# A change to a kernel

A Trainium2 kernel in raw Bass. Each change is traced through the code before it is run; then its result is given, and at the end why.

## The inputs

From the reference program:

~~~python
kernel_name = 'mk_gnn_resnorm_d4_gnn_r8_887f20'
~~~

The reference program's inputs, by name, type and shape:

~~~text
x: float32 [1250, 1024]
src: int32 [21250]
dst: int32 [21250]
L0_gnn_qmask: float32 [50, 60, 2]
L0_gnn_W1: float32 [1024, 512]
L0_gnn_b1: float32 [512]
L0_gnn_gate_w: float32 [4, 1024, 1]
L0_gnn_gate_b: float32 [4, 1]
L1_gnn_W_self0: float32 [1024, 1024]
L1_gnn_W_neigh0: float32 [1024, 1024]
L1_gnn_b0: float32 [1024]
L1_gnn_W_self1: float32 [1024, 1024]
L1_gnn_W_neigh1: float32 [1024, 1024]
L1_gnn_b1: float32 [1024]
L2_gnn_W: float32 [1024, 1024]
L2_gnn_a: float32 [1, 2048]
L3_gnn_W: float32 [1024, 1024]
L3_gnn_b: float32 [1024]
~~~

## The kernel

This version passes the check below. Parts that the changes do not touch are left out, as marked.

~~~python
import numpy as np
import concourse.bass as bass
from concourse import mybir
from contextlib import ExitStack
from dataclasses import dataclass
from itertools import accumulate
N, D, E = 1250, 1024, 21250
T = 125
NT = N // T
NC = E // T
HW = 512
PER = E // N
# ... lines 13 to 19 left out
BLOCK = [(T * b + u, T * b + w) for b in range(NT) for u, w in CUTS]
NB = len(BLOCK)
KEYS = 42 * NT
WIN = [(max(0, (T * c - MARGIN) // PER), min(N - 1, (T * c + T - 1 + MARGIN) // PER)) for c in range(NC)]
SPAN = [[b for b in range(NB) if BLOCK[b][0] <= hi and lo < BLOCK[b][1]] for lo, hi in WIN]
C_FIRST = [min(c for c in range(NC) if b in SPAN[c]) for b in range(NB)]
C_LAST = [max(c for c in range(NC) if b in SPAN[c]) for b in range(NB)]
# ... lines 27 to 39 left out
class Waiter:
    def __init__(self, eng):
        self.eng, self.seen = eng, {}
    def wait_ge(self, sem, v):
        if v > self.seen.get(id(sem), 0):
            self.eng.wait_ge(sem, v)
            self.seen[id(sem)] = v
# ... lines 47 to 168 left out
def banks():
    idle, had, held, bank, before = list(range(6)), [None] * 6, {}, {}, {}
    for j, job in enumerate(JOBS):
        if job.kind == "x1":
            b = 4 + j % 2
            bank[j], before[j], had[b] = b, had[b], j
            continue
        b = idle.pop(0)
        bank[j], before[j] = b, had[b]
        had[b] = j
        if job.kind in ("mean", "self"):
# ... lines 180 to 182 left out
            else:
                idle += [bank[other], b] if JOBS[other].kind == "mean" else [b, bank[other]]
                had[bank[other]] = had[b] = j
        else:
            idle.append(b)
    return bank, before
BANK, BEFORE = banks()
PARTNER = {}
for _j, _job in enumerate(JOBS):
    if _job.second:
        PARTNER[_j] = next(i for i, o in enumerate(JOBS) if o.kind in ("mean", "self") and o.kind != _job.kind
                           and (o.d, o.half, o.layer) == (_job.d, _job.half, _job.layer))
W2_AT = {}
for _j, _job in enumerate(JOBS):
    if _job.layer == 1 and _job.half == 0 and (_job.kind == "self" or (_job.kind == "z" and _job.d > 3)):
        W2_AT[_j] = len(W2_AT)
def r_uses():
    of, by, n = {}, {}, 0
    for j, job in enumerate(JOBS):
        many = (0, 2, 1, 1)[job.layer] if job.kind == "gate" else \
            1 if (job.layer == 2 and job.second) or job.kind in ("att", "kept", "loop") or j in W2_AT else 0
        of[j] = list(range(n, n + many))
        for i in of[j]:
            by[i] = j
        n += many
# ... lines 208 to 218 stand in the diff
        if j and finishes(j - 1) == 1:
            amid[j - 1] = (len(all_), 6)
            all_.append(6)
        if j in ROWS:
            what = ["rows"]
        elif job.kind == "gate" and job.layer < 3:
            what = ["row"]
        elif job.layer == 1 and job.second:
            what = ["h"]
        elif job.layer == 2 and job.second and job.half == 0 and job.d < 4:
            what = ["wc"]
        elif f in (0, 1, 2):
# ... lines 231 to 233 left out
        of[j] = []
        g = 0
        for w in what:
            b = 6 + job.d % 2 if w in ("row", "rows", "wc") else 6 + g % 2
            g += w not in ("row", "rows", "wc")
            of[j].append((len(all_), w, b))
            all_.append(b)
    return of, all_, amid
GROUPS, GROUP_BANK, AMID = tail_groups()
AMID_AT = {j + 4: j for j in AMID}
# ... lines 244 to 246 left out
STORES = [j for j in range(NJ) if any(w not in ("row", "rows", "wc") for _, w, _ in GROUPS[j])]
WC_GROUPS = [i for j in range(NJ) for i, w, _ in GROUPS[j] if w == "wc"]
STORE = {j: i for i, j in enumerate(STORES)}
def gnn_program(nc, xT, x, es, ed, win, W1, b1, gw, gb, Ws0, Wn0, b0, Ws1, Wn1, bb1, W2, a2, W3, b3, out):
    f32, fr, bf, f16 = mybir.dt.float32, mybir.dt.float32r, mybir.dt.bfloat16, mybir.dt.float16
    i16, i32 = mybir.dt.int16, mybir.dt.int32
    ALU, ACT = mybir.AluOpType, mybir.ActivationFunctionType
    AXX = mybir.AxisListType.X
# ... lines 255 to 257 left out
    a_d = dram("a_d", (NT, 128, NT * T), i16)
    at_d = dram("at_d", (NT, 128, NT * T), i16)
# ... lines 260 to 273 left out
    with ctx:
        def sb(name, shape, dt, c=None):
            return (c or ctx).enter_context(nc.sbuf_tensor(name, shape, dt))
        def sem(name):
            return ctx.enter_context(nc.semaphore(name))
        te, ve, ac, po, sy = nc.tensor, nc.vector, nc.scalar, nc.gpsimd, nc.sync
# ... lines 280 to 283 left out
        xh = [sb(f"xh{i}", [128, 8, T], fr) for i in range(2)]
        XL = [sb(f"xl{i}", [128, 2 * HW], fr) for i in range(2)]
        xl = [t[:, 0:8 * T].rearrange("p (k n) -> p k n", k=8) for t in XL]
        ident = sb("ident", [128, 128], f32)
# ... lines 288 to 294 stand in the diff
        sm = sb("sm", [128, 16], f32)
        flags = sb("flags", [1, 2], i32)
        WC = sb("WC", [128, 2, 8], f32)
# ... lines 298 to 303 left out
        bank = [ctx.enter_context(nc.psum_tensor(f"bank{i}", [128, HW], f32)) for i in range(8)]
# ... lines 305 to 310 left out
        GSF = sb("GSF", [128, D], bf)
# ... lines 312 to 316 left out
        ArF = [sb(f"Ar{i}", [128, NT, T], i16) for i in range(2)]
        Ar = [t[0:T, :, :] for t in ArF]
        PB = sb("PB", [T, NT, T], f32)
        ca = ExitStack()
        ei = sb("ei", [T, 2, NC], i32, ca)
        ef = sb("ef", [T, 2, NC], f32, ca)
        wn_ = sb("wn_", [T, 3, NC], i16, ca)
        wt = sb("wt", [T, 2, NC], f32, ca)
        hi, lo, key, kb = (sb(n, [T, NC], f32, ca) for n in ("hi", "lo", "key", "kb"))
        lo16 = sb("lo16", [T, NC, 2], f16, ca)
        iot = sb("iot", [T, KEYS], f16, ca)
# ... lines 328 to 337 stand in the diff
        RF = [sb(f"R{i}", [128, HW], f32) for i in range(4)]
        UF = [sb(f"U{i}", [128, HW], f32) for i in range(2)]
        R, U = [r[0:T, :] for r in RF], [u[0:T, :] for u in UF]
# ... lines 341 to 350 left out
        d_edge, d_gb, d_b = sem("d_edge"), sem("d_gb"), sem("d_b")
        d_stage = [sem(f"d_stage{i}") for i in range(12)]
        d_xs = [sem(f"d_xs{i}") for i in range(2)]
        d_ar = [sem(f"d_ar{i}") for i in range(2)]
        d_t = [sem(f"d_t{i}") for i in range(2)]
        d_m = [sem(f"d_m{i}") for i in range(3)]
        d_r = [sem(f"d_r{i}") for i in range(4)]
        d_gw = [sem(f"d_gw{i}") for i in range(2)]
        d_yl = [sem(f"d_yl{i}") for i in range(2)]
# ... lines 360 to 365 stand in the diff
        d_or = [sem(f"d_or{i}") for i in range(2)]
# ... lines 367 to 373 stand in the diff
        s_mm, s_ms, s_tt, s_te = (sem(n) for n in ("s_mm", "s_ms", "s_tt", "s_te"))
        s_zh, s_zl, s_g, s_post, s_pq = (sem(n) for n in ("s_zh", "s_zl", "s_g", "s_post", "s_pq"))
        s_xr = sem("s_xr")
        s_xo, s_relu, s_rs, s_elu, s_w2, s_wc = (sem(n) for n in ("s_xo", "s_relu", "s_rs", "s_elu", "s_w2", "s_wc"))
        s_row, s_q, s_pu = (sem(n) for n in ("s_row", "s_q", "s_pu"))
        s_own = {n: sem(f"s_own_{n}") for n in ("v", "a", "p")}
        gS, gP = sem("gS"), sem("gP")
        own = {"v": 0, "a": 0, "p": 0}
        def chain(e, ins):
            own[e] += 1
            ins.then_inc(s_own[e], 1)
# ... lines 385 to 394 left out
        def r_release(q, i):
# ... lines 396 to 400 left out
            elif JOBS[j].kind == "gate" and JOBS[j].layer < 3:
                q.wait_ge(s_pu, NT * (JOBS[j].layer - 1) + JOBS[j].d + 1)
            elif finishes(j) == 3:
                for i in range(2):
                    q.wait_ge(d_or[i], 16 * (JOBS[j].d + 1))
            elif finishes(j) is not None:
                q.wait_ge(s_xo, FI[j] + 1)
            else:
                q.wait_ge(s_post, PI[j] + 1)
        def r_landed(q, i):
# ... lines 411 to 418 stand in the diff
        def row_group(k, d):
            if k:
                return GROUPS[J0[k - 1] + d][0][0]
            return ROW_GROUP if d < 4 else GROUPS[next(j for j in ROWS if d in ROWS[j])][0][0]
# ... lines 423 to 430 left out
        def bank_free(q, j):
# ... lines 432 to 436 left out
            elif JOBS[o].kind == "z":
# ... lines 438 to 442 left out
        def stage_free(q, g):
# ... lines 444 to 451 left out
            elif staging(g) > 9:
                for d in range(NT - 2, NT):
                    q.wait_ge(s_tt, GROUPS[fin_of(0, d)][-1][0] + 1)
# ... lines 455 to 457 left out
        def stage_count(g):
            return sum(staging(i) == staging(g) for i in range(g + 1))
        def fin_of(layer, d):
            return next(j for j in FJ if finishes(j) == layer and JOBS[j].d == d)
        def h_of(f, d):
            return next(j for j, job in enumerate(JOBS) if job.layer == 1 and job.second and (job.half, job.d) == (f, d))
        def u_free(q, j):
# ... lines 465 to 469 left out
            for o in prev[-2:]:
                if JOBS[o].layer == 1 and (o != prev[-1] or JOBS[j].layer != 1):
                    q.wait_ge(s_tt, GROUPS[o][-1][0] + 1)
                q.wait_ge(s_post, PI[o] + 1)
        def sync_program(_):
            q = Waiter(sy)
            def stage(g):
                h, k = divmod(g, 8)
                stage_free(q, g)
                sy.dma_start(STG[staging(g)], WHALF[h][k * 128:(k + 1) * 128, :]).then_inc(d_stage[staging(g)], 16)
# ... lines 480 to 494 left out
            def load_r(i, src):
                r_release(q, i - 4)
                sy.dma_start(RF[i % 4][:], src).then_inc(d_r[i % 4], 16)
            def load(j):
                job = JOBS[j]
                if job.kind in ("x1", "z", "self"):
# ... lines 501 to 511 left out
                    sy.dma_start(xs[i % 2][:], src.rearrange("p (k n) -> p k n", k=8)).then_inc(d_xs[i % 2], 16)
# ... lines 513 to 522 left out
                if job.kind == "kept":
                    t_release(q, T_BEFORE[j])
                    m_stored(q, ATT[job.d])
                    sy.dma_start(TF[t_slot(j)][:], m_d[job.d]).then_inc(d_t[t_slot(j)], 16)
                    return
                i = AI[j]
                if i < NT:
                    q.wait_ge(d_a[i % 2], 16 * (i // 2 + 1))
# ... lines 531 to 542 left out
                sy.dma_start(ArF[i % 2][:], src).then_inc(d_ar[i % 2], 16)
            def store_left(d):
                q.wait_ge(s_pu, d + 1)
                q.wait_ge(d_ul[d % 2], 16 * (d // 2))
                sy.dma_start(ul_d[d], UF[d % 2][:]).then_inc(d_ul[d % 2], 16)
            def late(j):
                job = JOBS[j]
                if j == LAST_GATE + 2:
                    q.wait_ge(s_post, PI[J0[3]])
                    for i in range(2):
                        sy.dma_start(GW[:, i, :], a2[0:1, i * D:(i + 1) * D].partition_broadcast(128)
                                     .rearrange("p o c -> p (o c)")).then_inc(d_gw[i], 16)
                if j in W2_AT:
# ... lines 556 to 558 left out
                    sy.dma_start(RF[i % 4][:], W2[k * 128:(k + 1) * 128, h * HW:(h + 1) * HW]).then_inc(d_r[i % 4], 16)
                    return
                if j + 2 < NJ and JOBS[j + 2].kind == "att":
                    o = j + 2
                    q.wait_ge(s_mul, e_done(o))
                    sy.dma_start(m_d[JOBS[o].d], T3[t_slot(o)]).then_inc(d_m[JOBS[o].d % 3], 16)
# ... lines 565 to 571 left out
                elif job.kind == "gate" and job.layer == 2:
# ... lines 573 to 575 left out
                elif job.kind == "gate" and job.layer == 3:
                    q.wait_ge(d_ul[d % 2], 16 * (d // 2 + 1))
                    load_r(R_OF[j][0], ul_d[d])
                elif R_OF[j]:
# ... lines 580 to 582 left out
            def result(j):
# ... lines 584 to 588 left out
                sy.dma_start(o[0:120, :], r[0:120, :]).then_inc(d_or[0], 16)
                sy.dma_start(o[120:T, :], r[120:T, :]).then_inc(d_or[1], 16)
            def store_x1(d):
                q.wait_ge(s_g, d + 1)
# ... lines 593 to 604 stand in the diff
            for g in range(8):
                stage(g)
            load(1)
            sy.dma_start(GB[:], gb.rearrange("k o -> o k").partition_broadcast(128).rearrange("p o k -> p (o k)")) \
                .then_inc(d_gb, 16)
            load_bias(b1, None)
            load_gate(0)
            load_gate(1)
            for b in range(NT):
# ... lines 614 to 622 stand in the diff
                if j == J0[3]:
                    build_over(q)
                if j < NJ:
                    late(j)
# ... lines 627 to 638 left out
        def tensor_program(_):
            q = Waiter(te)
            big = {}
            def x_part(j, k, upper=True):
                job, i = JOBS[j], XI[j]
                o = bank[BANK[j]][0:T, :]
# ... lines 645 to 652 left out
                if upper:
                    te.matmul(o, xh[i % 2][:, k, :], wh[s][:], start=(k == 0), stop=False)
                te.matmul(o, xh[i % 2][:, k, :], wl[s][:], start=False, stop=False)
                m = te.matmul(o, xl[i % 2][:, k, :], wh[s][:], start=False, stop=(k == 7))
                if k == 7:
                    m.then_inc(s_mm, 1)
            def x0_upper(k):
                q.wait_ge(s_xh, 1)
                q.wait_ge(s_wh, k + 1)
                te.matmul(bank[BANK[0]][0:T, :], xh[0][:, k, :], wh[k][:], start=(k == 0), stop=False)
# ... lines 663 to 667 left out
            def attention_row(j):
                if j not in AMID_AT:
                    return
                o = AMID_AT[j]
                i, b = AMID[o]
                d = JOBS[o].d
                q.wait_ge(s_te, same_bank_before(i) + 1)
# ... lines 675 to 689 stand in the diff
                for n, d in enumerate(which):
                    m = te.transpose(bank[b][0:T, n * T:(n + 1) * T], PQ[0][0][:, d:d + 1].to_broadcast([T, T]),
                                     ident[0:T, 0:T])
# ... lines 693 to 699 stand in the diff
                if b >= 4 and not stop:
                    q.wait_ge(s_ev, b - 3)
                return te.matmul(bank[b % 4][0:T, 0:w], zz[0:T, 0:T], zz[0:T, 0:w], start=not stop, stop=stop)
            def chunk(c):
# ... lines 704 to 706 left out
                for b in SPAN[c]:
                    if c == C_FIRST[b] and b >= 4:
                        q.wait_ge(s_ev, b - 3)
                    u, w = max(lo_, BLOCK[b][0]), min(hi_ + 1, BLOCK[b][1])
                    m = te.matmul(bank[b % 4][0:T, NT * (u - BLOCK[b][0]):NT * (w - BLOCK[b][0])],
                                  oL[c // BATCH % 2][:, c % BATCH, 0:T], oK[c % RING][:, NT * (u - lo_):NT * (w - lo_)],
                                  start=(c == C_FIRST[b]), stop=(c == C_LAST[b]), skip_group_check=True)
                m.then_inc(s_ch, 1)
            def build():
# ... lines 716 to 718 left out
                te.matmul(bank[7][0:1, 0:1], sm[0:T, 1:2], ones[0:T, 0:1], start=True, stop=True).then_inc(s_row, 1)
                q.wait_ge(s_flag, 2)
                v = te.value_load(flags[0:1, 0:1], min_val=0, max_val=T)
                before = dict(q.seen)
                with te.If(v < 1):
                    for c in range(NC):
                        chunk(c)
                        if c in X0_AT:
                            x0_upper(X0_AT.index(c))
# ... lines 728 to 737 stand in the diff
                with te.Else():
                    te.sem_inc(gP, 1)
                    for t in range(NT):
                        for b in range(3 * t, 3 * t + 3):
                            zeroed(b, False)
                            w = NT * (BLOCK[b][1] - BLOCK[b][0])
                            with te.Fori(0, NC) as c:
                                te.wait_ge(gS, 2)
                                te.sem_clear(gS)
# ... lines 747 to 755 stand in the diff
                            x_product(t)
                q.seen = {k: min(n, after.get(k, 0)) for k, n in q.seen.items()}
# ... lines 758 to 764 stand in the diff
                job, i = JOBS[j], MI[j] % 3
                o = bank[BANK[j]][0:T, :]
                z = NT * z_generation(job)
                bank_free(q, j)
                full = job.kind in ("gate", "att", "kept")
                order = LAST_ORDER if j == LAST_GATE else range(NT)
                for n, s in enumerate(order):
# ... lines 772 to 776 left out
                    te.matmul(o, Mh[i][:, s, :], zh, start=(n == 0), stop=False)
                    if full:
                        te.matmul(o, Mh[i][:, s, :], zl, start=False, stop=False)
                        q.wait_ge(s_ml, part)
                        m = te.matmul(o, Ml[i][:, s, :], zh, start=False, stop=(n == NT - 1))
                    else:
                        if s == NT - 1:
                            q.wait_ge(s_ml, part)
                            with te.If(big["v"] > 0):
                                for r in range(NT):
                                    te.matmul(o, Ml[i][:, r, :], z_tile(z + r)[0], start=False, stop=False)
                        m = te.matmul(o, Mh[i][:, s, :], zl, start=False, stop=(s == NT - 1))
# ... lines 789 to 791 left out
                        attention_row(j)
                m.then_inc(s_mm, 1)
            def row_sums(j):
                d = JOBS[j].d
# ... lines 796 to 802 stand in the diff
                m.then_inc(s_row, 1)
            def tail(j):
                job = JOBS[j]
                f = finishes(j)
                n = 0
                for i, what, b in GROUPS[j]:
                    prev = same_bank_before(i)
                    if prev is not None:
                        q.wait_ge(s_te, prev + 1)
# ... lines 812 to 817 left out
                    if what == "row":
                        q.wait_ge(s_post, PI[j] + 1)
                        col = PQ[(job.layer + 1) % 2][0]
                        te.transpose(bank[b][0:T, 0:T], col[:, job.d:job.d + 1].to_broadcast([T, T]), ident[0:T, 0:T]) \
                            .then_inc(s_tt, 1)
                        continue
                    if what == "wc":
                        q.wait_ge(s_wc, 1)
                        a, g = divmod(job.d, 2)
                        for k in range(4):
                            m = te.transpose(bank[b][:, k * 128:(k + 1) * 128],
                                             WC[:, a, 4 * g + k:4 * g + k + 1].to_broadcast([128, 128]), ident[:, :])
                        m.then_inc(s_tt, 1)
# ... lines 831 to 837 left out
                    for k in range(4):
                        m = te.transpose(bank[b][:, k * T:(k + 1) * T], src[:, (4 * n + k) * 128:(4 * n + k + 1) * 128],
                                         ident[0:T, 0:T])
                    n += 1
                    m.then_inc(s_tt, 1)
            build()
            for j in range(NT - 1, NJ + 3):
                if j == J0[0]:
                    q.wait_ge(s_ev, NB)
# ... lines 847 to 855 left out
                if j == J0[0]:
                    q.wait_ge(s_flag, 3)
                    q.wait_ge(s_g, NT)
                    te.matmul(bank[5][0:1, 0:1], sm[0:T, 3:4], ones[0:T, 0:1], start=True, stop=True).then_inc(s_row, 1)
# ... lines 860 to 862 left out
        def scalar_program(_):
            q = Waiter(ac)
            def slab(g):
# ... lines 866 to 871 left out
                ac.copy(wh[g % NSLOT][:], STG[staging(g)]).then_inc(s_wh, 1)
            def first(j):
                job = JOBS[j]
                if job.kind in ("x1", "z", "self"):
# ... lines 876 to 879 left out
                    ac.copy(xh[i % 2][:], xs[i % 2][:]).then_inc(s_xh, 1)
# ... lines 881 to 896 left out
                ac.copy(Mh[i % 3][:], src[:]).then_inc(s_mh, 1)
            def first_part(j, part):
# ... lines 899 to 902 left out
                ac.copy(Mh[MI[j] % 3][:, blocks, :], Tt[t_slot(j)][:, blocks, :]).then_inc(s_mh, 1)
            def tanh(j, blocks):
                job, t = JOBS[j], Tt[t_slot(j)]
                k, d = job.layer, job.d
                q.wait_ge(s_te, row_group(k, d) + 1)
                t_release(q, T_BEFORE[j])
                q.wait_ge(s_pad, 6)
# ... lines 910 to 917 left out
            def sums(j):
                t, d = Tt[t_slot(j)], JOBS[j].d
                q.wait_ge(s_pq, NT)
                q.wait_ge(s_te, AMID[fin_of(1, d)][0] + 1)
# ... lines 922 to 924 left out
                if t_slot(j) == 2 and d == 2:
                    for o in range(NT - 2, NT):
                        q.wait_ge(s_tt, GROUPS[fin_of(1, o)][-1][0] + 1)
# ... lines 928 to 933 left out
            def exps(j):
                q.wait_ge(s_leak, JOBS[j].d + 1)
                ac.activation(Tt[t_slot(j)], Tt[t_slot(j)], ACT.Exp, scale=-1.0).then_inc(s_exp, 1)
            def z_upper(i, n, src, scale):
                if scale is None:
                    ac.copy(z_tile(i)[0], src).then_inc(s_zh, 1)
                else:
                    ac.activation(z_tile(i)[0], src, ACT.Copy, scale=scale[:, n:n + 1]).then_inc(s_zh, 1)
            def post(j):
# ... lines 943 to 953 left out
                elif job.layer == 1 and job.second:
                    q.wait_ge(s_post, PI[j] + 1)
                    ac.activation(U[d % 2], U[d % 2], ACT.Relu).then_inc(s_relu, 1)
                elif job.kind in ("att", "kept"):
# ... lines 958 to 961 left out
                    ac.activation(U[0], p, ACT.Relu, scale=RS[:, d:d + 1]).then_inc(s_elu, 1)
                    ac.activation(U[1], p, ACT.Exp, scale=RS[:, d:d + 1]).then_inc(s_elu, 1)
            def apply(j):
# ... lines 965 to 973 left out
                q.wait_ge(s_rstd, i + 1)
                q.wait_ge(s_pad, 8)
# ... lines 976 to 979 left out
                if i >= 2:
                    q.wait_ge(d_xo[i % 2], 16 * (i // 2))
                    last = FJ[i - 2]
                    if GROUPS[last]:
                        q.wait_ge(s_tt, GROUPS[last][-1][0] + 1)
# ... lines 985 to 987 left out
                ac.activation(X[:, HW:D], right, ACT.Identity, bias=m[:, 5:6], scale=m[:, 3:4]).then_inc(s_xo, 1)
                q.wait_ge(s_own["a"], own["a"])
                q.wait_ge(s_xo, i + 1)
                ac.dma_start(x_d[f][JOBS[j].d], XF[i % 2][:]).then_inc(d_xo[i % 2], 16)
            def result(j):
# ... lines 993 to 995 left out
                q.wait_ge(s_rstd, FI[j] + 1)
# ... lines 997 to 1000 left out
                ac.dma_start(o[0:120, :], G[0:120, d, :]).then_inc(d_ol[0], 16)
                ac.dma_start(o[120:T, :], G[120:T, d, :]).then_inc(d_ol[1], 16)
            def tail(j):
# ... lines 1004 to 1006 left out
                for i, what, b in GROUPS[j]:
                    q.wait_ge(s_tt, i + 1)
                    if what == "wc":
                        a, g = divmod(job.d, 2)
                        q.wait_ge(s_w2, 16)
                        ac.copy(GW[:, a, g * HW:(g + 1) * HW], bank[b][:]).then_inc(s_te, 1)
# ... lines 1013 to 1016 left out
                    if what == "row":
                        ac.activation(PB[:, job.d, :], bank[b][0:T, 0:T], ACT.Identity,
                                      bias=GB[0:T, job.layer + 1:job.layer + 2]).then_inc(s_te, 1)
# ... lines 1020 to 1022 left out
                    ac.copy(XT[:, 4 * n:4 * n + 4, :], bank[b][:, 0:4 * T].rearrange("p (a c) -> p a c", c=T)) \
                        .then_inc(s_te, 1)
                    n += 1
                if n:
                    q.wait_ge(s_te, GROUPS[j][-1][0] + 1)
# ... lines 1028 to 1032 left out
                    ac.dma_start(dst, XT[:, 0:4 * n, :]).then_inc(d_xt, 16)
            def attention_row(j):
                if j not in AMID_AT:
                    return
                i, b = AMID[AMID_AT[j]]
                q.wait_ge(s_tt, i + 1)
                ac.copy(PB[:, JOBS[AMID_AT[j]].d, :], bank[b][0:T, 0:T]).then_inc(s_te, 1)
            def z_first(d):
                q.wait_ge(s_g, d + 1)
                q.wait_ge(s_deg, 2 if d < 5 else 4)
                z_upper(d, d, G[:, d, :], DIS)
            def rows(b, which):
                n = len(which)
                q.wait_ge(d_gb, 16)
                ac.activation(PB[:, which.start:which.stop, :], bank[b][0:T, 0:n * T].rearrange("p (a c) -> p a c", c=T),
                              ACT.Identity, bias=GB[0:T, 0:1]).then_inc(s_te, 1)
            def counts(t):
# ... lines 1050 to 1074 stand in the diff
                ac.copy(GF[96:128, n, :], zz[96:128, :]).then_inc(s_zz, 1)
            first(0)
            for g in range(8):
                slab(g)
            first(1)
            for t in range(NT):
                if t > 4:
                    first(t)
# ... lines 1083 to 1089 stand in the diff
                    for i in range(2):
                        ac.copy(TF[i][96:128, :], zz[96:128, 0:1].to_broadcast([32, NT * T])).then_inc(s_pad, 1)
                if t == 7:
                    for d in range(3):
                        z_first(d)
                if t == 8:
                    for d in range(3, 5):
# ... lines 1097 to 1102 stand in the diff
                z_first(d)
            tanh(J0[0] + 1, blocks_of(J0[0] + 1, EARLY))
            build_over(q)
            for j in range(NT - 1, NJ + 3):
# ... lines 1107 to 1109 left out
                for i in FIRST_AT.get(j, []):
                    if i in MSPLIT:
                        first_part(i, EARLY)
                    elif i not in ESPLIT:
# ... lines 1114 to 1142 left out
        def vector_program(_):
            q = Waiter(ve)
            big = {}
            def mine():
                q.wait_ge(s_own["v"], own["v"])
# ... lines 1148 to 1221 left out
            def gates(i, src, slot, last):
# ... lines 1223 to 1226 left out
                ve.tensor_tensor_reduce(out=GS[:, 0:HW], in0=src, in1=GW[0:T, slot, HW:D], scale=1.0, scalar=0.0,
                                        op0=ALU.mult, op1=ALU.add, accum_out=PQ[slot][1][:, n:n + 1]).then_inc(s_q, 1)
# ... lines 1229 to 1232 left out
            def stats_left(j, left):
                i, d = FI[j], JOBS[j].d
                if i >= NT:
                    q.wait_ge(s_rstd, i - NT + 1)
# ... lines 1237 to 1249 left out
            def apply_right(j):
                d, r = JOBS[j].d, R[R_OF[j][0] % 4]
                q.wait_ge(s_rstd, FI[j] + 1)
                ve.tensor_scalar(r, r, mv[:, d, 3:4], mv[:, d, 5:6], ALU.mult, ALU.add).then_inc(s_xr, 1)
            def after_apply(j):
# ... lines 1255 to 1258 left out
                q.wait_ge(s_te, WC_GROUPS[-1] + 1)
# ... lines 1260 to 1265 left out
                ve.tensor_tensor_reduce(out=GS[:], in0=XO[i % 2][:], in1=GW[0:T, 1, :], scale=1.0, scalar=0.0,
                                        op0=ALU.mult, op1=ALU.add, accum_out=PQ[0][0][:, d:d + 1]).then_inc(s_pq, 1)
            def post(j):
# ... lines 1269 to 1319 left out
                elif job.kind in ("att", "kept"):
# ... lines 1321 to 1329 left out
                    ins = ve.scalar_tensor_tensor(o, U[0], -1.0, R[r % 4], ALU.add, ALU.add)
# ... lines 1331 to 1335 left out
                elif job.kind == "loop":
# ... lines 1337 to 1348 left out
                    ins = ve.scalar_tensor_tensor(o, u, 0.0, R[r % 4], ALU.max, ALU.add)
# ... lines 1350 to 1373 left out
            def x1_post(d):
# ... lines 1375 to 1380 left out
                ve.tensor_tensor(G[:, d, :], bank[BANK[d]][0:T, :], B[0:T, :], ALU.add).then_inc(s_g, 1)
# ... lines 1382 to 1388 left out
            def large_known():
                q.wait_ge(s_row, 2)
                ve.tensor_copy(flags[0:1, 1:2], bank[5][0:1, 0:1]).then_inc(s_flag, 1)
                q.wait_ge(s_flag, 4)
                big["v"] = ve.value_load(flags[0:1, 1:2], min_val=0, max_val=T)
            def prologue():
# ... lines 1395 to 1401 left out
                chain("v", ve.reduce_max(sm[0:T, 0:1], wt[:].rearrange("p a c -> p (a c)"), AXX))
                mine()
                ve.tensor_scalar(sm[0:T, 1:2], sm[0:T, 0:1], 0.0, None, ALU.is_gt).then_inc(s_flag, 1)
                chain("v", ve.tensor_scalar(hi[:], ef[:, 0, :], 1.0 / T, -62.0 / T, ALU.mult, ALU.add))
                mine()
                chain("v", ve.tensor_scalar(lo[:], hi[:], 12582912.0, None, ALU.add))
                mine()
                chain("v", ve.tensor_scalar(hi[:], lo[:], -12582912.0, None, ALU.add))
                mine()
                q.wait_ge(s_row, 1)
                ve.tensor_copy(flags[0:1, 0:1], bank[7][0:1, 0:1]).then_inc(s_flag, 1)
                chain("v", ve.scalar_tensor_tensor(lo[:], hi[:], -float(T), ef[:, 0, :], ALU.mult, ALU.add))
                chain("v", ve.scalar_tensor_tensor(key[:], ef[:, 1, :], float(NT), hi[:], ALU.mult, ALU.add))
                mine()
                chain("v", ve.tensor_copy(lo16[:], lo[:].unsqueeze(2).to_broadcast([T, NC, 2])))
                chain("v", ve.tensor_tensor(kb[:], key[:], wn_[:, 2, :], ALU.subtract))
                mine()
# ... lines 1419 to 1434 left out
            def build():
# ... lines 1436 to 1438 left out
                with ve.If(v < 1):
                    for c in range(HEAD, NC):
# ... lines 1441 to 1446 left out
                        for n in range(NT - 1):
                            if c == X_AT[8 * n] - 8 if n < 8 else c == NC - 8:
                                second(n)
# ... lines 1450 to 1456 stand in the diff
                            z_lower(d, d, G[:, d, :], DIS)
                after, q.seen = q.seen, before
                own.update(mark)
# ... lines 1460 to 1494 left out
                z_lower(5, 5, G[:, 5, :], DIS)
                x1_post(NT - 1)
                for d in range(6, NT - 1):
# ... lines 1498 to 1506 stand in the diff
                ve.reciprocal(DEGI[:, u:w], DD[:, 0, u:w]).then_inc(s_deg, 1)
            prologue()
            build()
# ... lines 1510 to 1559 left out
        def gpsimd_program(_):
            q = Waiter(po)
            def mine():
                q.wait_ge(s_own["p"], own["p"])
            def rsqrt(o, v, tmp, exponent):
# ... lines 1565 to 1572 left out
                return po.tensor_tensor(o, o, tmp, ALU.mult)
            def ahead(j):
# ... lines 1575 to 1580 left out
                if job.layer == 1:
# ... lines 1582 to 1584 left out
                    po.tensor_tensor(UF[d % 2][:], RF[r[0] % 4][:], RF[r[1] % 4][:], ALU.add).then_inc(s_pu, 1)
                else:
                    q.wait_ge(s_zl, 3 * NT + d + 1)
                    q.wait_ge(s_post, PI[j] + 1)
                    po.tensor_tensor(G[:, d, :], R[r[0] % 4], G[:, d, :], ALU.add).then_inc(s_pu, 1)
            def second(j):
# ... lines 1591 to 1598 left out
                po.tensor_tensor(s, t[:, 0:5, :], t[:, 5:10, :], ALU.add).then_inc(s_half, 1)
            def soon(j):
# ... lines 1601 to 1607 left out
                chain("p", rsqrt(m[:, 3:4], m[:, 2:3], m[:, 4:5], half[0:T, 0:1]))
                mine()
                po.tensor_scalar(m[:, 5:6], m[:, 0:1], m[:, 3:4], -1.0, ALU.mult, ALU.mult).then_inc(s_rstd, 1)
            def rsqrt_degrees(u, w, n):
                q.wait_ge(s_deg, n)
                rsqrt(DR[:, :, u:w], DD[:, :, u:w], DT[:, :, u:w], half[0:T, :].rearrange("p (a c) -> p a c", a=2)[:, :, u:w]) \
                    .then_inc(s_deg, 1)
            po.iota(iot[:], [[1, KEYS]], base=0, channel_multiplier=0, allow_small_or_imprecise_dtypes=True) \
                .then_inc(s_pool0, 1)
            chain("p", po.memset(ident[:], 0.0))
            mine()
            po.affine_select(out=ident[:], in_=ident[:], compare_op=ALU.not_equal, fill=1.0, base=0,
                             pattern=[[-1, 128]], channel_multiplier=1).then_inc(s_pool0, 1)
# ... lines 1621 to 1629 stand in the diff
                for i in FIRST_AT.get(j, []):
                    second(i)
                if j == J0[0]:
                    build_over(q)
                    q.wait_ge(s_deg, 4)
                    for i, t in enumerate(XF):
                        po.memset(t[96:128, :], 0.0).then_inc(s_pad, 1)
                        q.wait_ge(s_pad, 7 + i)
# ... lines 1638 to 1677 left out
~~~

## The check

Each version is built for the chip and then run in the instruction-level simulator with its race detector on. The run must end, and the outputs must be finite and agree with the reference within bounds. A version can fail by a data race, a semaphore race, a deadlock, NaN or inf, wrong values, a read of memory that it has not written, or a refusal by the build. The simulator fills memory that was never written with NaN and refuses most reads of bytes that still belong to an earlier tile.

## Change 1, to the kernel above

~~~diff
--- before.py
+++ after.py
@@ -208,11 +208,11 @@
     return of, by
 R_OF, R_BY = r_uses()
 ROWS = {7: range(4, 8), 9: range(8, 10)}
-def at_group(b, n):
-    return 3 * b + n + (b == NT - 1)
-ROW_GROUP = 3 * (NT - 1)
+ROW_GROUP = 0
+LAST_GROUPS = (1, 2, 3)
+TURNED = 4
 def tail_groups():
-    of, all_ = {}, [6 + i % 2 for i in range(3 * NT + 1)]
+    of, all_ = {}, [6 + i % 2 for i in range(TURNED)]
     amid = {}
     for j, job in enumerate(JOBS):
         f = finishes(j)
@@ -288,7 +288,7 @@
         ones = sb("ones", [128, 4], f32)
         half = sb("half", [128, 2 * NT], f32)
         DEG = sb("DEG", [T, NT], f32)
-        DEG3 = sb("DEG3", [T, NT, 3], f32)
+        DEG3 = sb("DEG3", [T, 3], f32)
         DD, DR, DT = (sb(f"DD{i}", [T, 2, NT], f32) for i in range(3))
         DIS, D3 = DR[:, 0, :], DR[:, 1, :]
         DEGI = sb("DEGI", [T, NT], f32)
@@ -328,10 +328,11 @@
         oK = [sb(f"oK{i}", [T, KEYS], bf, ca) for i in range(RING)]
         oL = [sb(f"oL{i}", [T, BATCH, T + 1], bf, ca) for i in range(2)]
         zz = sb("zz", [128, HW], bf, ca)
-        Af = [sb(f"Af{i}", [T, NT, T], f32, ca) for i in range(2)]
-        AF16 = [sb(f"A16{i}", [128, NT, T], i16, ca) for i in range(2)]
-        AT16 = [sb(f"AT16{i}", [128, NT, T], i16, ca) for i in range(2)]
-        A16 = [t[0:T, :, :] for t in AF16]
+        Af = sb("Af", [T, NT, T], f32, ca)
+        AS = sb("AS", [T, NT, T], bf, ca)
+        AF16 = [sb(f"A16{i}", [128, NT, 128], i16, ca) for i in range(2)]
+        AT16 = [sb(f"AT16{i}", [128, NT, 128], i16, ca) for i in range(2)]
+        A16 = [t[0:T, :, 0:T] for t in AF16]
         ca.close()
         Mh += [sb(f"Mh{i}", [T, NT, T], fr) for i in (1, 2)]
         Ml += [sb(f"Ml{i}", [T, NT, T], fr) for i in (1, 2)]
@@ -360,6 +361,7 @@
         d_ul = [sem(f"d_ul{i}") for i in range(2)]
         d_a = [sem(f"d_a{i}") for i in range(2)]
         d_at = [sem(f"d_at{i}") for i in range(2)]
+        d_turn = [sem(f"d_turn{i}") for i in range(2)]
         d_xt = sem("d_xt")
         d_xo = [sem(f"d_xo{i}") for i in range(2)]
         d_ol = [sem(f"d_ol{i}") for i in range(2)]
@@ -367,7 +369,7 @@
         s_pad, s_p, s_zz = sem("s_pad"), sem("s_p"), sem("s_zz")
         s_pool0, s_flag, s_a16, s_ok, s_ol, s_ch, s_ev = (sem(n) for n in (
             "s_pool0", "s_flag", "s_a16", "s_ok", "s_ol", "s_ch", "s_ev"))
-        s_deg, s_rstd = sem("s_deg"), sem("s_rstd")
+        s_deg, s_dsum, s_rstd = sem("s_deg"), sem("s_dsum"), sem("s_rstd")
         s_xh, s_xl, s_wh, s_wl = (sem(n) for n in ("s_xh", "s_xl", "s_wh", "s_wl"))
         s_tanh, s_sum, s_leak, s_exp, s_mul = (sem(n) for n in ("s_tanh", "s_sum", "s_leak", "s_exp", "s_mul"))
         s_mh, s_ml, s_half, s_diag = (sem(n) for n in ("s_mh", "s_ml", "s_half", "s_diag"))
@@ -411,8 +413,9 @@
             q.wait_ge(d_r[i % 4], 16 * (i // 4 + 1))
         def build_over(q):
             q.wait_ge(s_ch, NC)
-            q.wait_ge(s_te, 3 * NT + 1)
-            q.wait_ge(s_a16, NT)
+            q.wait_ge(s_te, TURNED)
+            q.wait_ge(s_dsum, NT - 1)
+            q.wait_ge(s_a16, 1)
             for i in range(2):
                 q.wait_ge(d_a[i], 16 * (NT // 2))
                 q.wait_ge(d_at[i], 16 * (NT // 2))
@@ -593,12 +596,24 @@
                 q.wait_ge(d_yl[d % 2], 16 * (d // 2))
                 sy.dma_start(yl_d[d], GF[:, d, :]).then_inc(d_yl[d % 2], 16)
             def store_counts(b):
-                q.wait_ge(s_a16, b + 1)
+                if b < NT - 1:
+                    q.wait_ge(s_ev, 3 * b + 3)
+                else:
+                    q.wait_ge(s_a16, 1)
                 q.wait_ge(d_a[b % 2], 16 * (b // 2))
-                sy.dma_start(a_d[b].rearrange("p (a c) -> p a c", c=T), AF16[b % 2][:]).then_inc(d_a[b % 2], 16)
-                q.wait_ge(s_te, at_group(b, 2) + 1)
+                if b < NT - 1:
+                    q.wait_ge(d_at[b % 2], 16 * (b // 2))
+                    if b >= 2:
+                        q.wait_ge(s_dsum, b - 1)
+                    sy.dma_start_transpose(AT16[b % 2][:], AF16[b % 2][:].rearrange("p a c -> p (a c)")).then_inc(d_turn[b % 2], 16)
+                sy.dma_start(a_d[b].rearrange("p (a c) -> p a c", c=T), AF16[b % 2][:, :, 0:T]).then_inc(d_a[b % 2], 16)
+            def store_turned(b):
+                if b < NT - 1:
+                    q.wait_ge(d_turn[b % 2], 16 * (b // 2 + 1))
+                else:
+                    q.wait_ge(s_te, TURNED)
                 q.wait_ge(d_at[b % 2], 16 * (b // 2))
-                sy.dma_start(at_d[b].rearrange("p (a c) -> p a c", c=T), AT16[b % 2][:]).then_inc(d_at[b % 2], 16)
+                sy.dma_start(at_d[b].rearrange("p (a c) -> p a c", c=T), AT16[b % 2][:, :, 0:T]).then_inc(d_at[b % 2], 16)
             sy.dma_start(ei[:, 0, :], es).then_inc(d_edge, 16)
             sy.dma_start(wn_[:], win.rearrange("p (a c) -> p a c", a=3)).then_inc(d_edge, 16)
             load(0)
@@ -614,9 +629,12 @@
                 if b + 2 < NT:
                     load(b + 2)
                 store_counts(b)
+                if b:
+                    store_turned(b - 1)
                 if b == NT - 3:
                     load(J0[0])
                     load(J0[0] + 1)
+            store_turned(NT - 1)
             for d in range(NT - 1):
                 store_x1(d)
             for j in range(NT - 1, NJ + 3):
@@ -675,15 +693,14 @@
                 q.wait_ge(s_pq, d + 1)
                 te.transpose(bank[b][0:T, 0:T], PQ[0][1][:, d:d + 1].to_broadcast([T, T]), ident[0:T, 0:T]) \
                     .then_inc(s_tt, 1)
-            def at_part(b, n):
-                i = at_group(b, n)
+            def at_part(n):
+                i = LAST_GROUPS[n]
                 u, w = COLS3[n]
-                q.wait_ge(s_ev, 3 * b + 3)
+                q.wait_ge(s_ev, NB)
                 if i >= 2:
                     q.wait_ge(s_te, i - 1)
                 for k in range(u, w):
-                    m = te.transpose(bank[6 + i % 2][0:T, (k - u) * T:(k - u + 1) * T], Af[b % 2][:, k, :],
-                                     ident[0:T, 0:T])
+                    m = te.transpose(bank[6 + i % 2][0:T, (k - u) * T:(k - u + 1) * T], Af[:, k, :], ident[0:T, 0:T])
                 m.then_inc(s_tt, 1)
             def rows(i, b, which):
                 q.wait_ge(s_q, which.stop)
@@ -693,7 +710,6 @@
                 m.then_inc(s_tt, 1)
             def first_rows():
                 q.wait_ge(s_p, 4)
-                q.wait_ge(s_te, ROW_GROUP - 1)
                 rows(ROW_GROUP, 6 + ROW_GROUP % 2, range(0, 4))
             def zeroed(b, stop):
                 w = NT * (BLOCK[b][1] - BLOCK[b][0])
@@ -728,10 +744,6 @@
                         for u in range(X_UNITS):
                             if X_AT[u] == c:
                                 x_part(u // 8, u % 8, u >= 8)
-                        for b in range(NT - 1):
-                            for n in range(3):
-                                if c == C_LAST[3 * b + 2] + 4 + 2 * n:
-                                    at_part(b, n)
                         if c == C_LAST[3 * NT - 4] + 10:
                             first_rows()
                 after, q.seen = q.seen, before
@@ -747,9 +759,6 @@
                                 te.matmul(bank[b % 4][0:T, 0:w], oL[0][:, 0, 0:T], oK[0][:, 0:w], start=False,
                                           stop=False).then_inc(gP, 1)
                             zeroed(b, True).then_inc(s_ch, C_LAST[b] - (C_LAST[b - 1] if b else -1))
-                        if t < NT - 1:
-                            for n in range(3):
-                                at_part(t, n)
                         if t == NT - 2:
                             first_rows()
                         if t < 8:
@@ -758,7 +767,7 @@
                 for k in range(4):
                     x_part(8, k)
                 for n in range(3):
-                    at_part(NT - 1, n)
+                    at_part(n)
                 for k in range(4, 8):
                     x_part(8, k)
             def m_product(j):
@@ -796,7 +805,7 @@
                 q.wait_ge(s_half, d + 1)
                 if d >= 2:
                     q.wait_ge(s_rs, d - 1)
-                q.wait_ge(s_te, 3 * NT + 1 + len(AMID) + sum(1 for o in range(j) for _ in GROUPS[o]))
+                q.wait_ge(s_te, TURNED + len(AMID) + sum(1 for o in range(j) for _ in GROUPS[o]))
                 for c in range(NT // 2):
                     m = te.matmul(bank[6 + d % 2][0:T, 0:1], GW[0:T, d % 2, c * T:(c + 1) * T], ones[0:T, 0:1],
                                   start=(c == 0), stop=(c == NT // 2 - 1))
@@ -1050,25 +1059,32 @@
                 for n, (u, w) in enumerate(CUTS):
                     b = 3 * t + n
                     q.wait_ge(s_ch, C_LAST[b] + 1)
-                    if t >= 2 and n == 0:
-                        q.wait_ge(s_tt, at_group(t - 2, 2) + 1)
-                        q.wait_ge(s_a16, t - 1)
-                    ac.activation(Af[t % 2][:, :, u:w], bank[b % 4][0:T, 0:NT * (w - u)].rearrange("p (i s) -> p s i", s=NT),
+                    if t >= 2 and n == 0 and t < NT - 1:
+                        q.wait_ge(d_a[t % 2], 16 * (t // 2))
+                        q.wait_ge(d_turn[t % 2], 16 * (t // 2))
+                    q.wait_ge(s_pad, 4)
+                    to = A16[t % 2] if t < NT - 1 else Af[:]
+                    ac.activation(to[:, :, u:w], bank[b % 4][0:T, 0:NT * (w - u)].rearrange("p (i s) -> p s i", s=NT),
                                   ACT.Copy).then_inc(s_ev, 1)
-                if t >= 2:
+                if t == NT - 1:
                     q.wait_ge(d_a[t % 2], 16 * (t // 2))
-                q.wait_ge(s_ev, 3 * t + 3)
-                q.wait_ge(s_pad, 2)
-                ac.copy(A16[t % 2], Af[t % 2][:]).then_inc(s_a16, 1)
-            def counts_turned(t):
+                    q.wait_ge(d_turn[t % 2], 16 * (t // 2))
+                    q.wait_ge(s_ev, NB)
+                    ac.copy(A16[t % 2], Af[:]).then_inc(s_a16, 1)
+            def degree_sums(t):
+                q.wait_ge(d_turn[t % 2], 16 * (t // 2 + 1))
+                if t:
+                    q.wait_ge(s_dsum, t)
+                ac.activation(AS[:], AT16[t % 2][0:T, :, 0:T], ACT.Copy, accum_out=DEG[:, t:t + 1]).then_inc(s_dsum, 1)
+            def last_turned():
                 for n, (u, w) in enumerate(COLS3):
-                    i = at_group(t, n)
+                    i = LAST_GROUPS[n]
                     q.wait_ge(s_tt, i + 1)
-                    if t >= 2 and n == 0:
-                        q.wait_ge(d_at[t % 2], 16 * (t // 2))
-                    q.wait_ge(s_pad, 4)
-                    ac.activation(AT16[t % 2][0:T, u:w, :], bank[6 + i % 2][0:T, 0:(w - u) * T]
-                                  .rearrange("p (a c) -> p a c", c=T), ACT.Copy, accum_out=DEG3[:, t, n:n + 1]).then_inc(s_te, 1)
+                    if n == 0:
+                        q.wait_ge(d_at[1], 16 * (NT // 2 - 1))
+                        q.wait_ge(s_dsum, NT - 2)
+                    ac.activation(AT16[1][0:T, u:w, 0:T], bank[6 + i % 2][0:T, 0:(w - u) * T]
+                                  .rearrange("p (a c) -> p a c", c=T), ACT.Copy, accum_out=DEG3[:, n:n + 1]).then_inc(s_te, 1)
             ac.dma_start(ei[:, 1, :], ed).then_inc(d_edge, 16)
             q.wait_ge(s_zz, 1)
             for n in range(NT):
@@ -1083,7 +1099,10 @@
                 counts(t)
                 if 1 <= t < 4:
                     first(t + 1)
-                counts_turned(t)
+                if 1 <= t < NT - 1:
+                    degree_sums(t - 1)
+                elif t == NT - 1:
+                    last_turned()
                 if t == 1:
                     q.wait_ge(s_pad, 4)
                     slab_split(q, 5)
@@ -1097,6 +1116,7 @@
                         z_first(d)
                     q.wait_ge(s_tt, ROW_GROUP + 1)
                     rows(6 + ROW_GROUP % 2, range(0, 4))
+                    degree_sums(t)
             tanh(J0[0], blocks_of(J0[0], EARLY))
             first_part(J0[0], EARLY)
             for d in range(5, NT - 1):
@@ -1450,7 +1470,7 @@
                         for n in range(7):
                             if c == X_END[n] + RING:
                                 x1_post(n)
-                        if c == C_LAST[14] + 12:
+                        if c == C_LAST[17] + 12:
                             degrees(0, 5)
                         if c in (150, 155, 160):
                             d = (150, 155, 160).index(c)
@@ -1498,9 +1518,11 @@
                     z_lower(d, d, G[:, d, :], DIS)
                 times(J0[0] + 1, EARLY)
             def degrees(u, w):
-                q.wait_ge(s_te, at_group(w - 1, 2) + 1)
-                chain("v", ve.reduce_sum(DEG[:, u:w], DEG3[:, u:w, :], AXX))
-                mine()
+                q.wait_ge(s_dsum, min(w, NT - 1))
+                if w == NT:
+                    q.wait_ge(s_te, TURNED)
+                    chain("v", ve.reduce_sum(DEG[:, NT - 1:NT], DEG3[:], AXX))
+                    mine()
                 chain("v", ve.tensor_scalar(DD[:, 0, u:w], DEG[:, u:w], 1.0, None, ALU.max))
                 chain("v", ve.tensor_scalar(DD[:, 1, u:w], DEG[:, u:w], 1.0, None, ALU.add))
                 mine()
@@ -1621,9 +1643,11 @@
             po.memset(ones[:], 1.0).then_inc(s_pool0, 1)
             chain("p", po.memset(half[:], -0.5))
             mine()
-            for i, t in enumerate(AF16 + AT16):
+            for i, t in enumerate(AF16):
                 po.memset(t[96:128, :, :], 0.0).then_inc(s_pad, 1)
-                q.wait_ge(s_pad, i + 1)
+                q.wait_ge(s_pad, 2 * i + 1)
+                po.memset(t[:, :, T:128], 0.0).then_inc(s_pad, 1)
+                q.wait_ge(s_pad, 2 * i + 2)
             rsqrt_degrees(0, 5, 1)
             rsqrt_degrees(5, NT, 3)
             for j in range(NT - 1, NJ + 3):
~~~

### Trace

1. The hunks, in order:
   - `at_group` goes; `ROW_GROUP = 0`, `LAST_GROUPS = (1, 2, 3)`, `TURNED = 4`, so the group list starts with banks 6, 7, 6, 7.
   - `DEG3` becomes [T, 3].
   - One `Af`; new bf16 `AS`; `AF16`/`AT16` become [128, 10, 128] i16.
   - New semaphores `d_turn` (two) and `s_dsum`.
   - `build_over` waits on new counts.
   - `store_counts` gains a DMA transpose; `store_turned` is split off and called one trip later.
   - PE: `at_part` runs only for the last row block; `first_rows` loses a wait; calls leave both branches; `row_sums` uses `TURNED`.
   - ACT: `counts` writes i16 directly; `degree_sums` and `last_turned` are new.
   - DVE: `degrees` waits `s_dsum`; its call moves to `C_LAST[17] + 12`.
   - Pool: pads are `AF16` rows 96:128 and columns T:128.

2. Space. Old bytes per partition: 2*5000 + 2*2500 + 2*2500 = 20000. New: 5000 + 2500 + 2*2560 + 2*2560 = 17740. `DEG3` shrinks by 108. The space shrinks.

3. Is every byte the transpose reads written? It reads all 128 x 1280 elements of `AF16`. Rows 96:128 come from the first memset, columns 125:128 of every row from the second, and rows 0:125 x columns 0:125 from three activations cut by `CUTS`. Pool waits `2*i+1`, then `2*i+2`: 1, 2, 3, 4. ACT has `q.wait_ge(s_pad, 4)` before its first activation, so the overlap on rows 96:125 is ordered. Later users of `s_pad` (6, then 7 + i) still see four from Pool. SP waits `s_ev` at `3*b+3`, which follows ACT's pad wait.

4. Is the transpose legal? It is issued from SP, 2-byte, SBUF destination, 128 partitions, no compute. These meet the terms on the Trainium skill's DMA page, which also asks for 32-byte alignment. Tile sizes 2560 are multiples of 32; the base address depends on the allocator's rounding, which is not printed. The flat input [128, (a c)] turned gives (a p) rows of 128, landing as `AT16[p, a, c] = AF16[c, a, p]`, the block transpose wanted. All transposes go through SP, one stream, so the two-stream corruption does not arise here.

5. `AF16` reuse. `counts(2)` waits `d_a[0] >= 16` and `d_turn[0] >= 16`: both readers of block 0. `counts(8)` waits 64 on each, from blocks 0, 2, 4, 6. Trip 9 writes `Af`, waits `d_a[1] >= 64`, `d_turn[1] >= 64` (blocks 1, 3, 5, 7) and `s_ev >= 30`, then copies. `Af` is written once, and `at_part` waits `s_ev` NB.

6. `AT16` reuse. The transpose of b waits `d_at[b%2] >= 16*(b//2)` and `s_dsum >= b-1`. For b=2 that is store 0 and sum 0; for b=8, 64 and 7, that is sums 0..6. For block 9, `last_turned` waits `d_at[1] >= 64` and `s_dsum >= 8`, so store 7 and sum 7 are over. Its rows 125:128 remain the zeros turned from block 7's pad columns. `d_turn[p]` has one transfer in flight: transpose b+2 follows store b, issued after the wait on transpose b.

7. Are there nine increments of `s_dsum`? Trips 1..8 give sums 0..7, and the call in the t == 8 part gives sum 8. `build_over` asks NT-1 = 9. `AS` is rewritten only after `s_dsum >= t`. That count also covers the reads of `AT16` and the completion of transpose 8; `d_a` and `d_at` at 80 cover the stores.

8. PSUM groups. Group 0 (bank 6) is the gate rows; `rows` raises `s_te` to 1. Group 1 (bank 7) has no wait: the earlier user is the flag matmul, which DVE copied before `s_flag` reached 2, awaited by PE. Group 2 waits `s_te >= 1`, group 3 waits `s_te >= 2`. ACT's order is `rows` at t=8, then `last_turned` at t=9, matching indices 0..3. The dropped wait `ROW_GROUP - 1` guarded transposes that no longer exist. Final `s_te` is 4, matching `TURNED` in `build_over`, `row_sums` and `degrees`. `row_group` gives `ROW_GROUP` for d < 4, so `tanh` waits 1, and later groups are appended at 4.

9. Degrees. `accum_out=DEG[:, t:t+1]` is f32, and counts sum over the turned block's 1250 elements, with the three pad columns and rows excluded. The ScalarE page says the accumulator adds fp32 results. `degrees(0, 5)` waits 5; `degrees(5, NT)` waits 9 and `s_te` 4, then reduces `DEG3` to column 9, with `mine()` before its use. Every column has a writer.

10. Deadlock: ACT now waits on SP more tightly. `degree_sums(t-1)` needs SP trip t-1, which runs `load(t+1)` first, which presumably needs `second(t-1)` on DVE at chunk `X_AT[8*(t-1)] - 8`. Can ACT's stall hold DVE short of it? After `counts(t)`, `s_ev` is 3t+3, and PE may open blocks through 3t+6, about 17 chunks or more further. For t=5, DVE stops in `degrees(0, 5)` at `C_LAST[17] + 12`, around 114 plus margin (750*17/125 = 102). It needs sum 4, so `load(6)`, so `second(4)` before that chunk. `X_AT` is left out; 64 units over 170 chunks put unit 32 near the middle, earlier than 114.

11. Same question at t=7: DVE waits at chunk 150 for z tiles made after `degree_sums(6)`, which needs `load(8)` and `second(6)`. Unit 48 minus 8 would fall near 125, before 150. At t=8, ACT has evicted 27, so PE may open every block. SP's trip 8 needs `s_ev` 27, `d_at[0]` 64 and `s_dsum` 7, all obtainable; trip 7's gate loads need `d_a` 16, already issued. No cycle appears, on plausible `X_AT` values.

12. The move of `degrees(0, 5)` from `C_LAST[14]` fits: sum 4 runs after `counts(5)`, which needs chunk `C_LAST[17]`, already issued by DVE at 12 beyond it. At the old place PE would still need chunks up to `C_LAST[17]`, so the move avoids a stall on unmade chunks.

13. Stores: `store_turned(b-1)` for b=1..9, then `store_turned(9)`: ten, five per semaphore. `a_d` and `at_d` keep T columns through the slice `0:T`.

14. Weighing: no fault is certain on any printed line. The riskiest access is the transpose into `AT16[b % 2]`, closed by the `d_at` and `s_dsum` waits. Remaining risk lies in the unseen `X_AT` schedule (a hang) and the builder's terms for the transpose call. The forecast is a pass.

Verdict before the run: it passes the check (chance of passing: 76 in 100).

### Result

The version passed the check.

## Why change 1 passed

A near version failed with a semaphore race:

~~~text
SemaphoreRace: Activation (I-13827) waits for semaphore $138 d_turn >= 16, which can be met by SP (I-17148) (incremented it to 16) and also by SP (I-17153) (incremented it to 32): on hardware the wait may pass after either.
~~~

From that version to this one:

~~~diff
--- before.py
+++ after.py
@@ -362,5 +362,5 @@
         d_a = [sem(f"d_a{i}") for i in range(2)]
         d_at = [sem(f"d_at{i}") for i in range(2)]
-        d_turn = sem("d_turn")
+        d_turn = [sem(f"d_turn{i}") for i in range(2)]
         d_xt = sem("d_xt")
         d_xo = [sem(f"d_xo{i}") for i in range(2)]
@@ -606,9 +606,9 @@
                     if b >= 2:
                         q.wait_ge(s_dsum, b - 1)
-                    sy.dma_start_transpose(AT16[b % 2][:], AF16[b % 2][:].rearrange("p a c -> p (a c)")).then_inc(d_turn, 16)
+                    sy.dma_start_transpose(AT16[b % 2][:], AF16[b % 2][:].rearrange("p a c -> p (a c)")).then_inc(d_turn[b % 2], 16)
                 sy.dma_start(a_d[b].rearrange("p (a c) -> p a c", c=T), AF16[b % 2][:, :, 0:T]).then_inc(d_a[b % 2], 16)
             def store_turned(b):
                 if b < NT - 1:
-                    q.wait_ge(d_turn, 16 * (b + 1))
+                    q.wait_ge(d_turn[b % 2], 16 * (b // 2 + 1))
                 else:
                     q.wait_ge(s_te, TURNED)
@@ -1062,5 +1062,5 @@
                     if t >= 2 and n == 0 and t < NT - 1:
                         q.wait_ge(d_a[t % 2], 16 * (t // 2))
-                        q.wait_ge(d_turn, 16 * (t - 1))
+                        q.wait_ge(d_turn[t % 2], 16 * (t // 2))
                     q.wait_ge(s_pad, 4)
                     to = A16[t % 2] if t < NT - 1 else Af[:]
@@ -1069,9 +1069,9 @@
                 if t == NT - 1:
                     q.wait_ge(d_a[t % 2], 16 * (t // 2))
-                    q.wait_ge(d_turn, 16 * (t - 1))
+                    q.wait_ge(d_turn[t % 2], 16 * (t // 2))
                     q.wait_ge(s_ev, NB)
                     ac.copy(A16[t % 2], Af[:]).then_inc(s_a16, 1)
             def degree_sums(t):
-                q.wait_ge(d_turn, 16 * (t + 1))
+                q.wait_ge(d_turn[t % 2], 16 * (t // 2 + 1))
                 if t:
                     q.wait_ge(s_dsum, t)
~~~

The easiest place to break is the completion count of the DMA transposes. SP issues transpose 1 in `store_counts(1)` before `store_turned(0)` waits for transpose 0, so two are in flight. With a single `d_turn`, they raise it to 16 and 32 on one semaphore. The near version's message names exactly this: an Activation wait for `d_turn >= 16` that either of two SP increments can meet. The wait is likely the one in `degree_sums(0)`, since `Waiter` drops the repeat at 16 in `counts(2)`.

The rule comes from the message. The DMA page supports it: engines post their +1 independently, so transpose 1's early increments can fill the count while transpose 0 is still landing, and it asks for one semaphore per in-flight slot.

The passing version has `.then_inc(d_turn[b % 2], 16)` and waits for `16 * (b // 2 + 1)`. Blocks 0 and 1 now count apart. Block 2 shares `d_turn[0]` with block 0, but its transpose is issued after SP's own wait in `store_turned(0)`, after `q.wait_ge(s_dsum, b - 1)`, which is 1 and so follows ACT's sum 0, and after `s_ev` 9, which follows ACT's `counts(2)`. Early passing on a chip is not run.

The trace in hindsight. The forecast was right. Step 6 decided it: one transfer in flight per `d_turn[p]`, with `s_dsum >= b-1` ahead of each reuse. It argued the count from SP's wait, and did not spell out that `s_dsum` also orders ACT's wait in `degree_sums` before the next increment. Steps 10 and 11 rested on a guess at `X_AT`, step 3 on the left-out `CUTS`, and step 4 on the tiles' unseen base alignment. The pass settles for the checker that the build accepts the transpose and that no deadlock arises; it settles nothing about the chip.

To carry over. When a change adds DMAs issued for alternating buffers, check whether the next one is issued before its issuer waits for the previous one; if so, and a wait counts only the previous one, give each slot its own semaphore or issue the next one behind the wait, and for each engine's wait on the last increment, the next one on that semaphore must follow either that wait or the last increment itself.
